# A change to a kernel

A Trainium2 kernel in Tile for eight cores. Each change is traced through the code before it is run; then its result is given, and at the end why.

## The inputs

From the reference program:

~~~python
kernel_name = 'mk_xattn_ffn_d1_seqx_r8_216fbb'
~~~

The reference program's inputs, by name, type and shape, before any split over the cores:

~~~text
x: bfloat16 [32, 64, 256]
ctx_2048: bfloat16 [32, 64, 256]
L0_ffn_gate_w: bfloat16 [8, 256]
L0_ffn_gate_bias: bfloat16 [8]
L0_ffn_shared_gw: bfloat16 [704, 256]
L0_ffn_shared_dw: bfloat16 [256, 352]
L0_ffn_up_w: bfloat16 [8, 352, 256]
L0_ffn_down_w: bfloat16 [8, 256, 176]
~~~

## The kernel

This version passes the check below. Lines that stand in the diff are not repeated here, as marked.

~~~python
# ... lines 1 to 4 stand in the diff
from concourse.libnrt import (
    PhysicalAddress,
    get_dma_mask_from_physical,
    logical_to_physical_core_id,
)
from concourse.masks import make_identity
F32 = mybir.dt.float32
BF = mybir.dt.bfloat16
FH = mybir.dt.float16
ACT = mybir.ActivationFunctionType
OP = mybir.AluOpType
AX = mybir.AxisListType
ET = mybir.EngineType
SHARD = ("core_a", "core_b", "hbm")
def input_shard_spec():
    return {"x": (SHARD, None, None), "ctx_2048": (SHARD, None, None)}
def kernel(tc, ins, outs):
    nc = tc.nc
    ins = {k: v[(slice(None),) * len(v.shape)] for k, v in ins.items()}
    out = outs[0][:, :, :]
    P = 128
    with (
        tc.sbuf_pool(name="const", bufs=1) as cp,
# ... lines 28 to 34 stand in the diff
    gate_w, gate_b = ins["L0_ffn_gate_w"], ins["L0_ffn_gate_bias"]
    sgw, sdw = ins["L0_ffn_shared_gw"], ins["L0_ffn_shared_dw"]
# ... lines 37 to 54 stand in the diff
        for s in range(2):
            nc.sync.dma_start(out=own_n[:, s, :], in_=upw[:, bass.ds(pid * 16 + 176 * s, 16), :])
        for q in range(2):
            nc.sync.dma_start(
                out=own_d[:, q, :].rearrange("p (e i) -> p e i", e=8),
                in_=dnw[:, q * 128 : (q + 1) * 128, bass.ds(pid * 16, 16)].rearrange("e c i -> c e i"),
            )
        sg_nat = cp.tile([P, 2, 2, 256], BF, name="sg_nat")
        sg_nat2 = cp.tile([96, 2, 256], BF, name="sg_nat2")
        sgr = sgw.rearrange("(s h) c -> h s c", s=2)
        nc.sync.dma_start(
            out=sg_nat[:].rearrange("p s k c -> p s (k c)"),
            in_=sgw.rearrange("(s h) c -> s (h c)", s=2)[:, : 256 * 256].rearrange("s (p f) -> p s f", p=P),
        )
        nc.sync.dma_start(out=sg_nat2[:], in_=sgr[256:352])
        lup = cp.tile([P, 2, 3, 256], BF, name="lup")
        for s in range(2):
            nc.sync.dma_start(
                out=lup[:, s].rearrange("p k c -> p (k c)"),
                in_=upw[:, 176 * s + 128 : 176 * s + 176, :].rearrange("e (i k) c -> e i (k c)", k=3),
            )
        ldn = cp.tile([P, 2, 8, 48], BF, name="ldn")
        for q in range(2):
# ... lines 78 to 309 stand in the diff
                if kind == "L":
                    return luT[:, idx, s, q * 128 : (q + 1) * 128]
# ... lines 312 to 427 stand in the diff
                    rank = arm.logical % 8
                    node = arm.node_id_4
                    base = arm.logical - rank
                    phys = [logical_to_physical_core_id(base + r, node) for r in range(8)]
                    if rank == 0:
                        total = sum(
                            bin(get_dma_mask_from_physical(phys[r], phys[0])).count("1") for r in range(1, 8)
                        )
                        cc.wait_entry_barrier(synchronizes=[recv[t][:]])
                        cc.wait_inc(cc.sems[t], total, acquire=[recv[t][:]])
                        nc.sync.dma_start(out=oview[t], in_=recv[t][:])
                    else:
                        pa = PhysicalAddress.from_phys(phys[0], node_id=node)
                        cc.remote_dma(
                            recv[t][:, rank, :], recv[t][:, 0, :], remote_sem=cc.sems[t],
                            pid=pa.pnc, routing_id=pa.rid,
                            dma_engine_mask=get_dma_mask_from_physical(phys[rank], phys[0]),
                        )
~~~

## The check

Each version is built for the chip and then run in the instruction-level simulator with its race detector on. The run must end, and the outputs must be finite and agree with the reference within bounds. A version can fail by a data race, a semaphore race, a deadlock, NaN or inf, wrong values, a read of memory that it has not written, or a refusal by the build. The simulator fills memory that was never written with NaN and refuses most reads of bytes that still belong to an earlier tile. Tile gives a tile its slot at its first write; tiles of one tag take their slots in the order in which the code first writes them, while other ready work may be reordered; a deadlock over slots is found when the kernel is built. The race detector takes semaphore waits and drains, with what follows from them, as order. Queue order serves between TensorE's matmuls and transposes, except in the row-tile case below; on another engine it does not order a compute instruction's write after an earlier compute instruction's read, whatever the distance. It also counts as data races, when nothing orders them, two engines on one PSUM bank and 32-partition quadrant, reads included; two matmuls from different row tiles of one tiling mode into one bank and quadrant; and two Pool instructions in which different Q7 cores both read or both write the same 16 partitions, the cores being counted from each operand's start partition. A wait on an engine's compute instruction covers its earlier compute instructions. Most reads of SBUF or PSUM bytes last written under another tensor's name are refused, padding included.

## Change 1, to the kernel above

~~~diff
--- before.py
+++ after.py
@@ -1,4 +1,3 @@
-import math
 import concourse.bass as bass
 import concourse.tile as tile
 from concourse import mybir
@@ -28,7 +27,7 @@
         tc.sbuf_pool(name="work", bufs=2) as wp,
         tc.psum_pool(name="ps", bufs=1) as pp,
     ):
-        with tc.manual_schedule():
+        if True:
             _body(tc, nc, ins, out, cp, wp, pp)
 def _body(tc, nc, ins, out, cp, wp, pp):
     x, ctx = ins["x"], ins["ctx_2048"]
@@ -37,18 +36,28 @@
     upw, dnw = ins["L0_ffn_up_w"], ins["L0_ffn_down_w"]
     P = 128
     if True:
+        head = tc.manual_schedule()
+        head.__enter__()
         idf = cp.tile([P, P], F32, name="idf")
         make_identity(nc, idf[:])
         idb = cp.tile([P, P], BF, name="idb")
         nc.vector.tensor_copy(idb[:], idf[:])
+        tiny = cp.tile([P, 1], F32, name="tiny")
+        nc.gpsimd.memset(tiny[:], 1e-30)
         mhalf = cp.tile([P, 1], F32, name="mhalf")
         nc.gpsimd.memset(mhalf[:], -0.5)
-        rec_e = cp.tile([P, 8], F32, name="rec_e")
-        nc.gpsimd.memset(rec_e[:], math.exp(-1.0))
+        g_nat = cp.tile([8, 256], BF, name="g_nat")
+        bias_b = cp.tile([P, 8], BF, name="bias_b")
+        nc.gpsimd.dma_start(out=g_nat[:], in_=gate_w)
+        nc.gpsimd.dma_start(out=bias_b[:], in_=gate_b.partition_broadcast(P))
         xt = cp.tile([P, 2, 256], BF, name="xt")
         ct = cp.tile([P, 2, 256], BF, name="ct")
-        nc.scalar.dma_start(out=xt[:], in_=x.flatten_outer_dims().rearrange("(t p) c -> p t c", p=P))
+        xv = x.flatten_outer_dims().rearrange("(t p) c -> p t c", p=P)
+        nc.sync.dma_start(out=xt[:, 0, :], in_=xv[:, 0, :])
+        nc.scalar.dma_start(out=xt[:, 1, :], in_=xv[:, 1, :])
         nc.scalar.dma_start(out=ct[:], in_=ctx.flatten_outer_dims().rearrange("(t p) c -> p t c", p=P))
+        sd_nat = cp.tile([P, 2, 352], BF, name="sd_nat")
+        nc.scalar.dma_start(out=sd_nat[:], in_=sdw.rearrange("(q p) h -> p q h", q=2))
         pid = nc.sync.partition_id()
         own_n = cp.tile([P, 2, 256], BF, name="own_n")
         own_d = cp.tile([P, 2, 128], BF, name="own_d")
@@ -78,232 +87,269 @@
             nc.sync.dma_start(
                 out=ldn[:, q], in_=dnw[:, q * 128 : (q + 1) * 128, 128:176].rearrange("e c i -> c e i")
             )
-        sd_nat = cp.tile([P, 2, 352], BF, name="sd_nat")
-        nc.sync.dma_start(out=sd_nat[:], in_=sdw.rearrange("(q p) h -> p q h", q=2))
-        g_nat = cp.tile([8, 256], BF, name="g_nat")
-        bias_b = cp.tile([P, 8], BF, name="bias_b")
         mine = cp.tile([P, 3, 256], BF, name="mine")
         wall = cp.tile([P, 8, 3, 256], BF, name="wall")
         recv = [cp.tile([P, 8, 256], BF, name=f"recv{t}") for t in range(2)]
         with tc.collective(
             replica_groups=[list(range(8))], shared_outs=[wall[:]] + [r[:] for r in recv], sems=3
         ) as cc:
-            nc.gpsimd.dma_start(out=g_nat[:], in_=gate_w)
-            nc.gpsimd.dma_start(out=bias_b[:], in_=gate_b.partition_broadcast(P))
             def ptile(n, name, rows=P):
                 return pp.tile([rows, n, 2, 128], BF, name=name, tag="tr", bufs=3)
             def f32v(ap):
                 return ap.bitcast(F32)
+            def evac(eng, dst, src):
+                if eng == "a":
+                    nc.scalar.copy(dst, src)
+                else:
+                    nc.vector.tensor_copy(dst, src)
             st1 = wp.tile([P, 2, 6], F32, name="st1")
             mv1 = wp.tile([P, 2, 2], F32, name="mv1")
             ve1 = wp.tile([P, 2], F32, name="ve1")
             rs1 = wp.tile([P, 2], F32, name="rs1")
             xc = [wp.tile([P, 256], F32, name="xc") for _ in range(2)]
-            qn = []
-            def ln1_stats(t):
+            qh = [wp.tile([P, 256], FH, name="qh") for _ in range(2)]
+            ql = [wp.tile([P, 256], FH, name="ql") for _ in range(2)]
+            def bn(t):
                 nc.vector.bn_stats(st1[:, t], xt[:, t, :])
+            def ag(t):
                 nc.vector.bn_aggr(mv1[:, t], st1[:, t])
-                nc.vector.tensor_scalar(ve1[:, t : t + 1], mv1[:, t, 1:2], 1e-5, 256.0, OP.add, OP.mult)
+            def rs(t):
                 nc.gpsimd.tensor_tensor(rs1[:, t : t + 1], ve1[:, t : t + 1], mhalf[:], op=OP.pow)
-            def ln1_center(t):
-                nc.vector.tensor_scalar(xc[t][:], xt[:, t, :], mv1[:, t, 0:1], None, OP.subtract)
-            def ln1_apply(t):
-                qh = wp.tile([P, 256], FH, name="qh")
-                nc.vector.tensor_scalar(qh[:], xc[t][:], rs1[:, t : t + 1], None, OP.mult)
-                ql = wp.tile([P, 256], FH, name="ql")
+            def ve(t):
+                nc.vector.tensor_scalar(ve1[:, t : t + 1], mv1[:, t, 1:2], 1e-5, None, OP.add)
+            def xcen(t):
+                nc.vector.tensor_scalar(xc[t][:], xt[:, t, :], mv1[:, t, 0:1], 1.0 / 16, OP.subtract, OP.mult)
+            def qhi(t):
+                nc.vector.tensor_scalar(qh[t][:], xc[t][:], rs1[:, t : t + 1], None, OP.mult)
+            def qha(t):
+                nc.scalar.activation(qh[t][:], xc[t][:], ACT.Copy, scale=rs1[:, t : t + 1])
+            def qlo(t):
                 nc.vector.scalar_tensor_tensor(
-                    ql[:], xc[t][:], rs1[:, t : t + 1], qh[:], OP.mult, OP.subtract
-                )
-                qn.append((qh, ql))
-            pown = ptile(3, "pown")
-            def own_up():
+                    ql[t][:], xc[t][:], rs1[:, t : t + 1], qh[t][:], OP.mult, OP.subtract
+                )
+            tr = {}
+            def ownT():
+                tr["pown"] = ptile(2, "pown")
                 for s in range(2):
                     for q in range(2):
-                        nc.tensor.transpose(pown[:, s, q, :], own_n[:, s, q * 128 : (q + 1) * 128], idb[:])
-            def own_down():
-                for q in range(2):
-                    nc.tensor.transpose(pown[:, 2, q, :], own_d[:, q, :], idb[:])
-                nc.scalar.copy(f32v(mine[:]), f32v(pown[:].rearrange("p n q m -> p n (q m)")))
-                return cc.remote_dma_broadcast_einops(
+                        nc.tensor.transpose(tr["pown"][:, s, q, :], own_n[:, s, q * 128 : (q + 1) * 128], idb[:])
+            def own(eng):
+                evac(eng, f32v(mine[:, 0:2]), f32v(tr["pown"][:, 0:2].rearrange("p n q m -> p n (q m)")))
+            def owndT():
+                tr["pownd"] = ptile(1, "pownd")
+                for q in range(2):
+                    nc.tensor.transpose(tr["pownd"][:, 0, q, :], own_d[:, q, :], idb[:])
+            def ownd(eng):
+                evac(eng, f32v(mine[:, 2:3]), f32v(tr["pownd"][:].rearrange("p n q m -> p n (q m)")))
+            def send():
+                tr["inc"] = cc.remote_dma_broadcast_einops(
                     wall[:].rearrange("p r n m -> p r (n m)"), mine[:].rearrange("p n m -> p (n m)"),
                     remote_sem=cc.sems[2], repeat="R p f -> S p R f",
                 )
+            def wait():
+                cc.wait_inc(cc.sems[2], tr["inc"], acquire=[wall[:]])
             gT = cp.tile([P, 2, 8], F32, name="gT")
             bias_f = cp.tile([P, 8], F32, name="bias_f")
-            def gate_prep():
-                pg = pp.tile([P, 2, 8], BF, name="pg", tag="tr", bufs=3)
-                for q in range(2):
-                    nc.tensor.transpose(pg[:, q, :], g_nat[:, q * 128 : (q + 1) * 128], idb[:8, :8])
-                nc.scalar.copy(gT[:], pg[:])
+            cT = cp.tile([P, 2, 2, 128], BF, name="cT")
+            def gateT():
+                tr["pg"] = pp.tile([P, 2, 8], BF, name="pg", tag="tr", bufs=3)
+                for q in range(2):
+                    nc.tensor.transpose(tr["pg"][:, q, :], g_nat[:, q * 128 : (q + 1) * 128], idb[:8, :8])
+            def gate(eng):
+                evac(eng, gT[:], tr["pg"][:])
+            def biasf():
                 nc.gpsimd.tensor_copy(bias_f[:], bias_b[:])
-            cT = cp.tile([P, 2, 2, 128], BF, name="cT")
-            def ctx_prep():
-                pct = ptile(2, "pct")
+            def ctxT():
+                tr["pct"] = ptile(2, "pct")
                 for t in range(2):
                     for k in range(2):
-                        nc.tensor.transpose(pct[:, t, k, :], ct[:, t, k * 128 : (k + 1) * 128], idb[:])
-                nc.scalar.copy(f32v(cT[:]), f32v(pct[:]))
+                        nc.tensor.transpose(tr["pct"][:, t, k, :], ct[:, t, k * 128 : (k + 1) * 128], idb[:])
+            def ctxe(eng):
+                evac(eng, f32v(cT[:]), f32v(tr["pct"][:]))
             sgT = cp.tile([P, 3, 2, 256], BF, name="sgT")
             luT = cp.tile([P, 3, 2, 256], BF, name="luT")
-            sdT = cp.tile([P, 2, 256], BF, name="sdT")
-            sdT2 = cp.tile([96, 256], BF, name="sdT2")
+            sdT = cp.tile([P, 3, 256], BF, name="sdT")
             ldT = cp.tile([P, 3, 256], BF, name="ldT")
             ldp = cp.tile([P, 2, 3, 128], BF, name="ldp")
-            def evac(eng, dst, src):
-                if eng == "act":
-                    nc.scalar.copy(dst, src)
-                elif eng == "pool":
-                    nc.gpsimd.tensor_copy(dst, src)
-                else:
-                    nc.vector.tensor_copy(dst, src)
-            def ld_perm():
+            def ldperm():
                 for q in range(2):
                     nc.gpsimd.tensor_copy(
                         ldp[:, q].rearrange("p k (e i) -> p k e i", e=8),
                         ldn[:, q].rearrange("p e (i k) -> p k e i", k=3),
                     )
-            def piece_sg(k, eng):
-                ps = ptile(2, "ps")
+            def sgt(k):
+                ps = tr["sg", k] = ptile(2, "ps")
                 M = 128 if k < 2 else 96
                 for s in range(2):
                     for q in range(2):
                         src = sg_nat[:, s, k, q * 128 : (q + 1) * 128] if k < 2 else sg_nat2[:, s, q * 128 : (q + 1) * 128]
                         nc.tensor.transpose(ps[:, s, q, :M], src, idb[:M, :M])
+            def sge(k, eng):
+                M = 128 if k < 2 else 96
                 evac(
                     eng,
                     f32v(sgT[:, k]).rearrange("p s (q m) -> p s q m", q=2)[:, :, :, : M // 2],
-                    f32v(ps[:])[:, :, :, : M // 2],
-                )
-            def piece_lu(k, eng):
-                ps = ptile(2, "ps")
+                    f32v(tr["sg", k][:])[:, :, :, : M // 2],
+                )
+            def lut(k):
+                ps = tr["lu", k] = ptile(2, "ps")
                 for s in range(2):
                     for q in range(2):
                         nc.tensor.transpose(ps[:, s, q, :], lup[:, s, k, q * 128 : (q + 1) * 128], idb[:])
-                evac(eng, f32v(luT[:, k]), f32v(ps[:].rearrange("p s q m -> p s (q m)")))
-            def piece_sd(eng):
-                ps = ptile(3, "ps")
+            def lue(k, eng):
+                evac(eng, f32v(luT[:, k]), f32v(tr["lu", k][:].rearrange("p s q m -> p s (q m)")))
+            def sdt():
+                ps = tr["sd"] = ptile(3, "ps")
                 for k in range(2):
                     for q in range(2):
                         nc.tensor.transpose(ps[:, k, q, :], sd_nat[:, q, k:256:2], idb[:])
                 for q in range(2):
                     nc.tensor.transpose(ps[:96, 2, q, :], sd_nat[:, q, 256:352], idb[:])
-                evac(eng, f32v(sdT[:]), f32v(ps[:, 0:2].rearrange("p s q m -> p s (q m)")))
-                evac(eng, f32v(sdT2[:]), f32v(ps[:96, 2].rearrange("p q m -> p (q m)")))
-            def piece_ld(eng):
-                ps = ptile(3, "ps")
+            def sde(eng):
+                evac(eng, f32v(sdT[:, 0:2]), f32v(tr["sd"][:, 0:2].rearrange("p s q m -> p s (q m)")))
+                evac(eng, f32v(sdT[:96, 2]), f32v(tr["sd"][:96, 2].rearrange("p q m -> p (q m)")))
+            def ldt():
+                ps = tr["ld"] = ptile(3, "ps")
                 for k in range(3):
                     for q in range(2):
                         nc.tensor.transpose(ps[:, k, q, :], ldp[:, q, k, :], idb[:])
-                evac(eng, f32v(ldT[:]), f32v(ps[:].rearrange("p s q m -> p s (q m)")))
-            scs, As = {}, {}
+            def lde(eng):
+                evac(eng, f32v(ldT[:]), f32v(tr["ld"][:].rearrange("p s q m -> p s (q m)")))
             av = pp.tile([P, 2, 256], F32, name="av", tag="acc", bufs=1)
-            def step_scores(t):
-                sc = [pp.tile([P, 2, 256], F32, name="sc", tag="mm", bufs=4) for _ in range(2)]
-                for i in range(2):
-                    for k in range(2):
-                        for b in range(2):
-                            rows = slice(64 * b, 64 * b + 64)
-                            nc.tensor.matmul(
-                                sc[b][:, k, :], ct[rows, t, k * 128 : (k + 1) * 128], qn[t][i][rows, :],
-                                start=i == 0 and k == 0, stop=i == 1 and k == 1,
-                            )
-                for b in range(2):
-                    scs[t, b] = sc[b]
-            def step_max(t, b):
-                nm = wp.tile([P, 2], F32, name="nm", bufs=4)
-                nc.vector.tensor_reduce(nm[:], scs[t, b][:], axis=AX.X, op=OP.max, negate=True)
-                scs[t, b] = (scs[t, b], nm)
-            def step_exp(t, b):
-                sc, nm = scs[t, b]
-                E = wp.tile([P, 2, 256], F32, name="E", bufs=4)
-                sm = wp.tile([P, 2], F32, name="sm", bufs=4)
+            scs, nms, Es, sms, rcs, cTs = {}, {}, {}, {}, {}, {}
+            def warm(n):
+                for _ in range(n):
+                    nc.tensor.matmul(
+                        av[:, 1, :], idb[:], sg_nat[:, 0].rearrange("p k c -> p (k c)")[:, 0:256],
+                        start=True, stop=True,
+                    )
+            def sc(t, i):
+                if i == 0:
+                    for b in range(2):
+                        scs[t, b] = pp.tile([P, 2, 256], F32, name="sc", tag="mm", bufs=4)
                 for k in range(2):
-                    nc.scalar.activation(
-                        E[:, k, :], sc[:, k, :], ACT.Exp, bias=nm[:, k : k + 1], scale=1.0,
-                        accum_out=sm[:, k : k + 1],
+                    for b in range(2):
+                        rows = slice(64 * b, 64 * b + 64)
+                        nc.tensor.matmul(
+                            scs[t, b][:, k, :], ct[rows, t, k * 128 : (k + 1) * 128], (qh, ql)[i][t][rows, :],
+                            start=i == 0 and k == 0, stop=i == 1 and k == 1,
+                        )
+            def mx(t, b, k):
+                if (t, b) not in nms:
+                    nms[t, b] = wp.tile([P, 2], F32, name="nm", bufs=4)
+                nc.vector.tensor_reduce(nms[t, b][:, k : k + 1], scs[t, b][:, k, :], axis=AX.X, op=OP.max, negate=True)
+            def mxs(t, b):
+                nms[t, b] = wp.tile([P, 2], F32, name="nm", bufs=4)
+                nc.vector.tensor_reduce(nms[t, b][:], scs[t, b][:], axis=AX.X, op=OP.max, negate=True)
+            def ex(t, b, k):
+                if (t, b) not in Es:
+                    Es[t, b] = wp.tile([P, 2, 256], FH, name="E", bufs=4)
+                    sms[t, b] = wp.tile([P, 2], F32, name="sm", bufs=4)
+                nc.scalar.activation(
+                    Es[t, b][:, k, :], scs[t, b][:, k, :], ACT.Exp, bias=nms[t, b][:, k : k + 1], scale=1.0,
+                    accum_out=sms[t, b][:, k : k + 1],
+                )
+            def rc(t, b):
+                rcs[t, b] = wp.tile([P, 2], F32, name="rc", bufs=4)
+                nc.vector.reciprocal(rcs[t, b][:], sms[t, b][:])
+            def cts(t, b):
+                cTs[t, b] = wp.tile([P, 2, 64], FH, name="cTs", bufs=4)
+                nc.vector.tensor_tensor(
+                    cTs[t, b][:], cT[:, t, :, 64 * b : 64 * b + 64],
+                    rcs[t, b][:].unsqueeze(2).to_broadcast([P, 2, 64]), op=OP.mult,
+                )
+            def avm(t, b):
+                for k in range(2):
+                    nc.tensor.matmul(
+                        av[64 * b : 64 * b + 64, t, :], cTs[t, b][:, k, :], Es[t, b][:, k, :],
+                        start=k == 0, stop=k == 1,
                     )
-                scs[t, b] = (E, sm)
-            def step_A(t, b):
-                E, sm = scs[t, b]
-                rc = wp.tile([P, 2], F32, name="rc", bufs=4)
-                nc.vector.reciprocal(rc[:], sm[:])
-                A = wp.tile([P, 2, 256], FH, name="A", bufs=4)
-                for k in range(2):
-                    nc.vector.tensor_scalar(A[:, k, :], E[:, k, :], rc[:, k : k + 1], None, OP.mult)
-                As[t, b] = A
-            def step_av(t, b):
-                rows = slice(64 * b, 64 * b + 64)
-                for k in range(2):
-                    nc.tensor.matmul(av[rows, t, :], cT[:, t, k, rows], As[t, b][:, k, :], start=k == 0, stop=k == 1)
-            x2s, mvs, rss, xTbs, webs, rts, xTfs = {}, {}, {}, {}, {}, {}, {}
-            def ln2_stats(t):
-                x2 = cp.tile([P, 256], F32, name=f"x2_{t}")
-                nc.vector.tensor_tensor(x2[:], av[:, t, :], xt[:, t, :], op=OP.add)
-                x2s[t] = x2
-                st = wp.tile([P, 6], F32, name="st")
-                mvs[t] = wp.tile([P, 2], F32, name="mv")
-                nc.vector.bn_stats(st[:], x2[:])
-                nc.vector.bn_aggr(mvs[t][:], st[:])
-                ve = wp.tile([P, 1], F32, name="ve")
-                nc.vector.tensor_scalar(ve[:], mvs[t][:, 1:2], 1e-5, None, OP.add)
-                rss[t] = wp.tile([P, 1], F32, name="rs")
-                nc.gpsimd.tensor_tensor(rss[t][:], ve[:], mhalf[:], op=OP.pow)
-            def ln2_b(t):
-                xnb = wp.tile([P, 256], BF, name="xnb")
-                nc.vector.tensor_scalar(xnb[:], x2s[t][:], mvs[t][:, 0:1], rss[t][:], OP.subtract, OP.mult)
-                pb = pp.tile([P, 2, 128], BF, name="pb", tag="tr", bufs=3)
-                for q in range(2):
-                    nc.tensor.transpose(pb[:, q, :], xnb[:, q * 128 : (q + 1) * 128], idb[:])
-                xTbs[t] = cp.tile([P, 2, 128], BF, name=f"xTb{t}")
-                nc.vector.tensor_copy(f32v(xTbs[t][:]), f32v(pb[:]))
-            def ln2_f(t):
-                xn = wp.tile([P, 2, 128], F32, name="xn")
+            x2s = [cp.tile([P, 256], F32, name=f"x2_{t}") for t in range(2)]
+            st2 = [cp.tile([P, 6], F32, name=f"st2_{t}") for t in range(2)]
+            mv2 = [cp.tile([P, 2], F32, name=f"mv2_{t}") for t in range(2)]
+            vs2 = [cp.tile([P, 1], F32, name=f"ve2_{t}") for t in range(2)]
+            rs2 = [cp.tile([P, 1], F32, name=f"rs2_{t}") for t in range(2)]
+            xc2 = [cp.tile([P, 256], F32, name=f"xc2_{t}") for t in range(2)]
+            xns = [cp.tile([P, 256], F32, name=f"xn_{t}") for t in range(2)]
+            xnbs = [cp.tile([P, 256], BF, name=f"xnb_{t}") for t in range(2)]
+            xTfs = [cp.tile([P, 2, 128], F32, name=f"xTf_{t}") for t in range(2)]
+            xTbs = [cp.tile([P, 2, 128], BF, name=f"xTb_{t}") for t in range(2)]
+            rts, pbs = {}, {}
+            def x2(t):
+                nc.vector.tensor_tensor(x2s[t][:], av[:, t, :], xt[:, t, :], op=OP.add)
+            def bn2(t):
+                nc.vector.bn_stats(st2[t][:], x2s[t][:])
+            def ag2(t):
+                nc.vector.bn_aggr(mv2[t][:], st2[t][:])
+            def rs2p(t):
+                nc.gpsimd.tensor_tensor(rs2[t][:], vs2[t][:], mhalf[:], op=OP.pow)
+            def ve2(t):
+                nc.vector.tensor_scalar(vs2[t][:], mv2[t][:, 1:2], 1e-5, None, OP.add)
+            def xcen2(t):
+                nc.vector.tensor_scalar(xc2[t][:], x2s[t][:], mv2[t][:, 0:1], None, OP.subtract)
+            def xna(t):
+                nc.scalar.activation(xns[t][:], xc2[t][:], ACT.Copy, scale=rs2[t][:])
+            def xnd(t):
+                nc.vector.tensor_scalar(xns[t][:], x2s[t][:], mv2[t][:, 0:1], rs2[t][:], OP.subtract, OP.mult)
+            def xnb(t):
+                nc.vector.tensor_scalar(xnbs[t][:], x2s[t][:], mv2[t][:, 0:1], rs2[t][:], OP.subtract, OP.mult)
+            def rtT(t):
+                rts[t] = pp.tile([P, 512], F32, name="rt", tag="tr", bufs=3)
+                for q in range(2):
+                    nc.tensor.transpose(rts[t][:, q * 128 : (q + 1) * 128], xns[t][:, q * 128 : (q + 1) * 128], idf[:])
+            def xTf(t, eng):
+                evac(eng, xTfs[t][:].rearrange("p q m -> p (q m)"), rts[t][:, 0:256])
+            def pbT(t):
+                pbs[t] = pp.tile([P, 2, 128], BF, name="pb", tag="tr", bufs=3)
+                for q in range(2):
+                    nc.tensor.transpose(pbs[t][:, q, :], xnbs[t][:, q * 128 : (q + 1) * 128], idb[:])
+            def xTb(t, eng):
+                if t in pbs:
+                    evac(eng, f32v(xTbs[t][:]), f32v(pbs[t][:]))
+                else:
+                    evac(eng, xTbs[t][:].rearrange("p q m -> p (q m)"), rts[t][:, 0:256])
+            rsl = [cp.tile([P, 8], F32, name=f"rsl_{t}") for t in range(2)]
+            zls = [cp.tile([P, 8], F32, name=f"zl_{t}") for t in range(2)]
+            rzs = [cp.tile([P, 8], F32, name=f"rz_{t}") for t in range(2)]
+            scr = [cp.tile([P, 8], F32, name=f"scr_{t}") for t in range(2)]
+            sbs = [cp.tile([P, 8], F32, name=f"sb_{t}") for t in range(2)]
+            m8s = [cp.tile([P, 8], F32, name=f"m8_{t}") for t in range(2)]
+            wsl = [cp.tile([P, 8], F32, name=f"wsl_{t}") for t in range(2)]
+            wsm = [cp.tile([P, 1], F32, name=f"wsm_{t}") for t in range(2)]
+            wrs = [cp.tile([P, 1], F32, name=f"wr_{t}") for t in range(2)]
+            wxs = [cp.tile([P, 8, 16], BF, name=f"wx_{t}") for t in range(2)]
+            webs = [cp.tile([P, 128], BF, name=f"web_{t}") for t in range(2)]
+            def lg(t):
+                for q in range(2):
+                    nc.tensor.matmul(rts[t][:, 256:264], xTfs[t][:, q, :], gT[:, q, :], start=q == 0, stop=q == 1)
+            def rsil(t):
+                nc.scalar.activation(rsl[t][:], rts[t][:, 256:264], ACT.Silu, bias=tiny[:])
+            def zl(t):
+                nc.vector.tensor_scalar(zls[t][:], rts[t][:, 256:264], 1e-30, None, OP.add)
+            def rz(t):
+                nc.vector.reciprocal(rzs[t][:], zls[t][:])
+            def sig(t):
+                nc.vector.tensor_tensor(scr[t][:], rsl[t][:], rzs[t][:], op=OP.mult)
+            def sb(t):
+                nc.vector.tensor_tensor(sbs[t][:], scr[t][:], bias_f[:], op=OP.add)
+            def m8(t):
+                nc.vector.max(m8s[t][:], sbs[t][:])
+            def wsel(t):
+                nc.vector.scalar_tensor_tensor(
+                    wsl[t][:], sbs[t][:], m8s[t][:, 1:2], scr[t][:], OP.is_ge, OP.mult, accum_out=wsm[t][:]
+                )
+            def wr(t):
+                nc.vector.reciprocal(wrs[t][:], wsm[t][:])
+            def wex(t):
                 nc.vector.tensor_scalar(
-                    xn[:].rearrange("t q p -> t (q p)"), x2s[t][:], mvs[t][:, 0:1], rss[t][:], OP.subtract, OP.mult
-                )
-                rt = pp.tile([P, 512], F32, name="rt", tag="tr", bufs=3)
-                rts[t] = rt
-                for q in range(2):
-                    nc.tensor.transpose(rt[:, q * 128 : (q + 1) * 128], xn[:, q, :], idf[:])
-                xTf = wp.tile([P, 2, 128], F32, name="xTf")
-                nc.scalar.copy(xTf[:].rearrange("p q m -> p (q m)"), rt[:, 0:256])
-                xTfs[t] = xTf
-            def route(t):
-                rt = rts[t]
-                pl = rt[:, 256:264]
-                for q in range(2):
-                    nc.tensor.matmul(pl, xTfs[t][:, q, :], gT[:, q, :], start=q == 0, stop=q == 1)
-                ex = wp.tile([P, 8], F32, name="ex")
-                if t == 0:
-                    nc.scalar.activation(ex[:], pl, ACT.Exp, scale=-1.0)
-                else:
-                    zl = wp.tile([P, 8], F32, name="zl")
-                    nc.vector.tensor_copy(zl[:], pl)
-                    nc.gpsimd.tensor_tensor(ex[:], rec_e[:], zl[:], op=OP.pow)
-                s1 = wp.tile([P, 8], F32, name="s1")
-                nc.vector.tensor_scalar(s1[:], ex[:], 1.0, None, OP.add)
-                scr = wp.tile([P, 8], F32, name="scr")
-                nc.vector.reciprocal(scr[:], s1[:])
-                sb = wp.tile([P, 8], F32, name="sb")
-                nc.vector.tensor_tensor(sb[:], scr[:], bias_f[:], op=OP.add)
-                m8 = wp.tile([P, 8], F32, name="m8")
-                nc.vector.max(m8[:], sb[:])
-                wsel = wp.tile([P, 8], F32, name="wsel")
-                wsum = wp.tile([P, 1], F32, name="wsum")
-                nc.vector.scalar_tensor_tensor(
-                    wsel[:], sb[:], m8[:, 1:2], scr[:], OP.is_ge, OP.mult, accum_out=wsum[:]
-                )
-                wr = wp.tile([P, 1], F32, name="wr")
-                nc.vector.reciprocal(wr[:], wsum[:])
-                wex = wp.tile([P, 8, 16], BF, name="wex")
-                nc.vector.tensor_scalar(
-                    wex[:], wsel[:].unsqueeze(2).to_broadcast([P, 8, 16]), wr[:], None, OP.mult
-                )
-                pw = rt[:, 384:512]
-                nc.tensor.matmul(pw, wex[:].rearrange("p a b -> p (a b)"), idb[:], start=True, stop=True)
-                web = cp.tile([P, 128], BF, name=f"web{t}")
-                nc.scalar.copy(web[:], pw)
-                webs[t] = web
+                    wxs[t][:], wsl[t][:].unsqueeze(2).to_broadcast([P, 8, 16]), wrs[t][:], None, OP.mult
+                )
+            def webT(t):
+                nc.tensor.matmul(
+                    rts[t][:, 384:512], wxs[t][:].rearrange("p a b -> p (a b)"), idb[:], start=True, stop=True
+                )
+            def web(t, eng):
+                evac(eng, webs[t][:], rts[t][:, 384:512])
             def up_lhs(kind, idx, s, q):
                 if kind == "S":
                     return sgT[:, idx, 1 - s, q * 128 : q * 128 + (128 if idx < 2 else 96)]
@@ -312,116 +358,90 @@
                 return wall[:, idx, s, q * 128 : (q + 1) * 128]
             def dn_rhs(kind, idx):
                 if kind == "S":
-                    return sdT[:, idx, :] if idx < 2 else sdT2[:]
+                    return sdT[: 128 if idx < 2 else 96, idx, :]
                 if kind == "L":
                     return ldT[:, idx, :]
                 return wall[:, idx, 2, :]
-            groups = [
-                [("S", 0), ("S", 1), ("S", 2)],
-                [("L", 0), ("L", 1), ("L", 2)],
-                [("R", 0), ("R", 1), ("R", 2), ("R", 3)],
-                [("R", 4), ("R", 5), ("R", 6), ("R", 7)],
-            ]
-            accs = {}
-            def ffn_up(t, gi):
-                grp = groups[gi]
+            S = [("S", i) for i in range(3)]
+            L = [("L", i) for i in range(3)]
+            R = [("R", i) for i in range(8)]
+            groups = {0: [S, L, R[0:4], R[4:8]], 1: [S[0:2], L, R[0:4], R[4:6], R[6:8], S[2:3]]}
+            accs, gs, us, sgs, sws, hs = {}, {}, {}, {}, {}, {}
+            def parts(grp):
                 n = len(grp)
-                pgt = pp.tile([P, n, 128], F32, name="pgt", tag="mm", bufs=4)
-                put = pp.tile([P, n, 128], F32, name="put", tag="mm", bufs=4)
-                for s, pt in ((0, pgt), (1, put)):
-                    for ci, (kind, idx) in enumerate(grp):
-                        M = 96 if (kind, idx) == ("S", 2) else 128
-                        for q in range(2):
-                            nc.tensor.matmul(
-                                pt[:M, ci, :], up_lhs(kind, idx, s, q), xTbs[t][:, q, :],
-                                start=q == 0, stop=q == 1,
-                            )
-                sg = wp.tile([P, n, 128], BF, name="sg", bufs=3)
-                h = wp.tile([P, n, 128], BF, name="h", bufs=3)
-                if gi == 0:
-                    for sl, M in ((slice(0, 2), 128), (slice(2, 3), 96)):
-                        nc.scalar.activation(sg[:M, sl, :], pgt[:M, sl, :], ACT.Silu)
-                        nc.vector.tensor_tensor(h[:M, sl, :], sg[:M, sl, :], put[:M, sl, :], op=OP.mult)
-                else:
-                    nc.scalar.activation(sg[:], pgt[:], ACT.Silu)
-                    sw = wp.tile([P, n, 128], BF, name="sw", bufs=3)
-                    nc.vector.tensor_tensor(
-                        sw[:], sg[:], webs[t][:].unsqueeze(1).to_broadcast([P, n, 128]), op=OP.mult
-                    )
-                    nc.vector.tensor_tensor(h[:], sw[:], put[:], op=OP.mult)
-                return h
-            def ffn_down(t, gi, h):
-                grp = groups[gi]
-                if gi == 0 and t == 0:
+                if grp[-1] == ("S", 2):
+                    return ([(slice(0, n - 1), 128)] if n > 1 else []) + [(slice(n - 1, n), 96)]
+                return [(slice(0, n), 128)]
+            def up(t, g, s):
+                grp = groups[t][g]
+                pt = (gs, us)[s][t, g] = pp.tile([P, len(grp), 128], F32, name="up", tag="mm", bufs=4)
+                for ci, (kind, idx) in enumerate(grp):
+                    M = 96 if (kind, idx) == ("S", 2) else 128
+                    for q in range(2):
+                        nc.tensor.matmul(
+                            pt[:M, ci, :], up_lhs(kind, idx, s, q), xTbs[t][:, q, :], start=q == 0, stop=q == 1
+                        )
+            def silu(t, g):
+                grp = groups[t][g]
+                sgs[t, g] = wp.tile([P, len(grp), 128], BF, name="sg", bufs=4)
+                for sl, M in parts(grp):
+                    nc.scalar.activation(sgs[t, g][:M, sl, :], gs[t, g][:M, sl, :], ACT.Silu)
+            def wmul(t, g, eng):
+                n = len(groups[t][g])
+                sws[t, g] = wp.tile([P, n, 128], BF, name="sw", bufs=4)
+                eng.tensor_tensor(
+                    sws[t, g][:], sgs[t, g][:], webs[t][:].unsqueeze(1).to_broadcast([P, n, 128]), op=OP.mult
+                )
+            def hmul(t, g):
+                grp = groups[t][g]
+                src = sws.get((t, g), sgs[t, g])
+                hs[t, g] = wp.tile([P, len(grp), 128], BF, name="h", bufs=4)
+                for sl, M in parts(grp):
+                    nc.vector.tensor_tensor(hs[t, g][:M, sl, :], src[:M, sl, :], us[t, g][:M, sl, :], op=OP.mult)
+            first, last = {}, {}
+            def down(t, g):
+                grp = groups[t][g]
+                if not accs:
                     accs[0] = pp.tile([P, 2, 256], F32, name="acc", tag="acc", bufs=1)
                 for ci, (kind, idx) in enumerate(grp):
                     M = 96 if (kind, idx) == ("S", 2) else 128
                     nc.tensor.matmul(
-                        accs[0][:, t, :], h[:M, ci, :], dn_rhs(kind, idx),
-                        start=gi == 0 and ci == 0, stop=gi == 3 and ci == len(grp) - 1,
+                        accs[0][:, t, :], hs[t, g][:M, ci, :], dn_rhs(kind, idx),
+                        start=g == first[t] and ci == 0, stop=g == last[t] and ci == len(grp) - 1,
                     )
-            def final_add(t):
+            def fin(t):
                 nc.vector.tensor_tensor(recv[t][:, 0, :], accs[0][:, t, :], x2s[t][:], op=OP.add)
-            ln1_stats(0)
-            ln1_center(0)
-            ln1_stats(1)
-            ln1_apply(0)
-            ctx_prep()
-            own_up()
-            step_scores(0)
-            own_inc = own_down()
-            ln1_center(1)
-            ln1_apply(1)
-            step_max(0, 0)
-            step_scores(1)
-            step_exp(0, 0)
-            step_max(0, 1)
-            step_exp(0, 1)
-            gate_prep()
-            piece_sg(0, "act")
-            step_max(1, 0)
-            step_A(0, 0)
-            step_av(0, 0)
-            step_exp(1, 0)
-            step_max(1, 1)
-            step_A(0, 1)
-            step_av(0, 1)
-            step_exp(1, 1)
-            piece_sg(1, "act")
-            piece_sg(2, "act")
-            ln2_stats(0)
-            ld_perm()
-            piece_lu(0, "act")
-            step_A(1, 0)
-            step_av(1, 0)
-            ln2_b(0)
-            ln2_f(0)
-            step_A(1, 1)
-            step_av(1, 1)
-            piece_lu(1, "act")
-            piece_lu(2, "act")
-            route(0)
-            ln2_stats(1)
-            piece_sd("act")
-            piece_ld("act")
-            ln2_b(1)
-            ln2_f(1)
-            hs = {}
-            hs[0, 0] = ffn_up(0, 0)
-            hs[0, 1] = ffn_up(0, 1)
-            route(1)
-            cc.wait_inc(cc.sems[2], own_inc, acquire=[wall[:]])
-            order = [(t, gi) for t in range(2) for gi in range(4)]
-            for n, (t, gi) in enumerate(order):
-                if n > 1:
-                    hs[t, gi] = ffn_up(t, gi)
-                if n > 0:
-                    pt, pg_ = order[n - 1]
-                    ffn_down(pt, pg_, hs[pt, pg_])
-                    if pg_ == 3:
-                        final_add(pt)
-            ffn_down(1, 3, hs[1, 3])
-            final_add(1)
+            order = """
+                bn_0 ag_0 ve_0 rs_0 bn_1 xcen_0 ag_1 qhi_0 ve_1 ctxT warm_4 xcen_1 sc_0_0 qlo_0 rs_1 sc_0_1
+                qha_1 qlo_1 sc_1_0 sc_1_1 mx_0_0_0 owndT mx_0_0_1 mx_1_1_1 ctxe_a ownT ex_0_0_0 mx_1_1_0
+                ex_0_0_1 mx_1_0_0 rc_0_0 mx_1_0_1 cts_0_0 ownd_a sgt_0 ex_1_1_1 own_a mxs_0_1 ex_1_0_0 ex_1_0_1
+                gateT rc_1_0 sgt_1 ex_1_1_0 ex_0_1_0 ex_0_1_1 avm_0_0 rc_1_1 cts_1_0 cts_1_1 sge_0_a gate_a
+                sge_1_a rc_0_1 avm_1_0 avm_1_1 cts_0_1 lut_2 avm_0_1 x2_1 bn2_1 sgt_2 lut_0 biasf x2_0 ag2_1
+                send lue_2_a ve2_1 bn2_0 sge_2_a rs2p_1 ag2_0 wait lut_1 ve2_0 rs2p_0 sdt xnd_1 lue_0_a lue_1_a
+                xnd_0 rtT_1 rtT_0 sde_v xTb_1_a xTf_1_a G_1_3 ldperm lg_1 xTb_0_v zl_1 G_0_3 rz_1 xTf_0_a lg_0
+                G_1_2 silu_1_3 rsil_1 silu_0_3 rsil_0 G_0_2 sig_1 G_1_0 zl_0 sb_1 rz_0 m8_1 sig_0 wsel_1 sb_0
+                G_1_1 wr_1 silu_1_2 m8_0 wsel_0 wex_1 wr_0 silu_0_2 G_0_0 webT_1 wex_0 web_1_v silu_1_0 G_1_4
+                silu_1_1 webT_0 wmul_1_2 wmul_1_3 web_0_a ldt U_1_2 wmul_0_2 silu_0_0 hmul_1_2 silu_1_4 G_0_1
+                U_0_2 silu_0_1 U_0_0 wmul_0_3 wmul_0_1 U_0_3 hmul_0_2 hmul_0_0 hmul_0_3 U_0_1 wmul_1_1 U_1_1
+                lde_v down_0_2 down_0_0 hmul_0_1 wmul_1_4 down_0_3 down_1_2 down_0_1 G_1_5 hmul_1_1 U_1_3 U_1_5
+                fin_0 U_1_4 hmul_1_3 silu_1_5 U_1_0 down_1_1 hmul_1_4 hmul_1_5 hmul_1_0 down_1_3 down_1_4
+                down_1_5 down_1_0 fin_1
+            """.split()
+            for t in range(2):
+                ds = [o for o in order if o.startswith(f"down_{t}_")]
+                first[t], last[t] = int(ds[0].split("_")[2]), int(ds[-1].split("_")[2])
+            fns = dict(locals())
+            for o in order:
+                name, *args = o.split("_")
+                if name == "G" or name == "U":
+                    up(int(args[0]), int(args[1]), "GU".index(name))
+                elif name == "wmulp":
+                    wmul(int(args[0]), int(args[1]), nc.gpsimd)
+                elif name == "wmul":
+                    wmul(int(args[0]), int(args[1]), nc.vector)
+                else:
+                    fns[name](*[int(v) if v.isdigit() else v for v in args])
+            head.__exit__(None, None, None)
             oview = out.flatten_outer_dims().rearrange("(r t p) c -> t p r c", r=8, t=2)
             for t in range(2):
                 for arm in tc.SwitchCoreId([ET.Pool, ET.SP], n=256):
~~~

### Trace

1. Hunks in order.
   - `import math` goes.
   - `with tc.manual_schedule()` around `_body` becomes `if True`. `head = tc.manual_schedule()` is entered by hand at the start of `_body` and left before the tail.
   - `rec_e` goes and `tiny` (1e-30) arrives. `g_nat`, `bias_b` and `sd_nat` load earlier, and `xt` loads in two halves.
   - `pown` splits into `pown` (2 blocks) and `pownd` (1 block), tag `tr`, bufs 3.
   - LN1 moves its 1/16 into `xcen`. `E` becomes fp16, and the softmax reciprocal moves into `cTs`.
   - `sdT2` folds into `sdT[:, 2]`. Four `warm` matmuls write `av[:, 1, :]`.
   - Routing uses silu(z)/z.
   - Groups for t=1 become six. `sg`, `sw` and `h` take bufs 4, and `up` tiles use tag `mm`, bufs 4.
   - A string `order` fixes the emission order.

2. Names. `math` was used only by the removed `rec_e`. `fns = dict(locals())` must not hold a variable that shadows a function. The variables `x`, `ct`, `t`, `s`, `S`, `L`, `R`, `ds`, `o` do not equal any token's function name. "G" and "U" go to `up`. This closes.

3. LN1 arithmetic. Before: (256(var+eps))^-0.5 = rstd/16. Now `xcen` multiplies by 1/16 and `rs` gives rstd, so `qh` and `ql` are the same product. The tokens `ve_0 rs_0 ... xcen_0 ag_1 qhi_0` write before they read, and `qha_1` follows `rs_1`. Values agree.

4. Attention. `cts` scales `cT[:, t, k, 64b:64b+64]` by `rc[:, k]`, and `E[:, k, :]` has the same 128 partitions, so A is refactored without loss. Both operands are fp16. `warm` reads `sg_nat[:, 0]`, DMA-written in full, and starts each group with `start=True`. `avm` later starts its own groups, each pair of k back to back, so no open group has its bits cleared by another.

5. Gate. silu(z+1e-30)/(z+1e-30) is the sigmoid. `rsil` is an ACT read and `zl` a DVE read of `rts[t][:, 256:264]`, one bank. Both are accesses to one tile, and Tile orders any same-bank pair of two engines within a tensor. No conflict.

6. `sdT[:96, 2]` is written by `sde` and read as `sdT[:96, 2, :]`; the 32 rows below are never read. Closed by `dn_rhs`.

7. `wall`: does a read precede the wait? The tokens run `send ... wait ... G_1_3`, and `mine` is filled by `own_a` and `ownd_a` before `send`. Every wall read follows.

8. Slots of tag `tr` (3). First writes: ctxT, owndT, ownT, sgt_0, gateT, sgt_1, lut_2, sgt_2, lut_0, lut_1, sdt, rtT_1, rtT_0, ldt. The 4th follows `ctxe_a`, the 5th `ownd_a`, the 6th `own_a`; the 7th to 9th follow sge_0, gate, sge_1. lut_1 follows lue_2 and sdt follows sge_2. rtT_1 and rtT_0 follow lue_0 and lue_1, and ldt follows `sde_v`. Each release stands earlier in the string.

9. Slots of tag `mm` (4). First, the four `sc` tiles, all read by `ex` before G_1_3. Then G13, G03, G12, G02, G10 (after silu_1_3), G11 (silu_0_3), G00 (silu_1_2), G14 (silu_0_2), U12 (silu_1_0), G01 (silu_1_1), U02 (silu_0_0), U00 (silu_1_4), U03 (hmul_1_2), U01 (silu_0_1), U11 (hmul_0_2), G15 (hmul_0_0), U13 (hmul_0_3), U15 (hmul_0_1), U14 (hmul_1_1), U10 (silu_1_5). By itself this tag is consistent.

10. Slots of tag `sg`: `wp.tile([P, len(grp), 128], BF, name="sg", bufs=4)`. Shapes differ, but the tag is the name, so four slots serve ten tiles. `silu` writes in this order: 13, 03, 12, 02, 10, 11, 00, 14, 01, 15. Who frees each? `wmul` reads `sgs` for routed and leftover groups. `hmul` reads it for 0_0, 1_0 and 1_5 through `sws.get((t, g), sgs[t, g])`.

11. The fifth write is `silu_1_0`, placed after `web_1_v`. At that place 13, 03, 12, 02 are live, and their readers `wmul_1_2 wmul_1_3` stand further on. Is that already a cycle? If all instructions are issued in strict code order, across the engines, yes. If only each engine's queue is fixed, DVE can go on: `wmul_1_2` needs `web_1_v` and silu_1_2, both earlier, then `wmul_1_3` runs. Two slots come free, and silu_1_0 and silu_1_1 take them. The lenient reading survives here and is continued.

12. Lenient reading, next trips. ACT: `web_0_a`, `silu_0_0`, `silu_1_4`, `silu_0_1`. DVE: `wmul_0_2`, `hmul_1_2`, `wmul_0_3`, `wmul_0_1`, then `hmul_0_2`, `hmul_0_0`, `hmul_0_3`, `wmul_1_1`.
    - silu_0_0 (7th) takes the slot freed by wmul_0_2. Live: 03, 10, 11, 00.
    - silu_1_4 (8th) takes the slot freed by wmul_0_3, which waits behind hmul_1_2. That needs U_1_2, whose `mm` slot silu_1_0 freed. Live: 10, 11, 00, 14.
    - silu_0_1 (9th) needs one of those four freed. 00 is freed by `hmul_0_0`, 11 by `wmul_1_1`, 14 by `wmul_1_4`, 10 by `hmul_1_0`.
    - Every one of these stands after `wmul_0_1` on DVE, and `wmul_0_1` reads `sgs[0, 1]`, which silu_0_1 writes.

    ACT waits for DVE and DVE waits for ACT. Count: eight written, four released before `wmul_0_1`, four slots, ninth wanted.

13. Could the order give way? `head = tc.manual_schedule()` is entered before all these instructions and left after the loop over `order`, so the emission order is the schedule, and DVE may not lift `hmul_0_0` over `wmul_0_1`. How that context behaves inside is not printed. The string has every sign of being a hand-fixed order.

14. Remaining places. `sw` (4): the fifth, wmul_0_1, follows hmul_1_2; wmul_1_1 follows hmul_0_2; wmul_1_4 follows hmul_0_3. `h` (4): the fifth, hmul_0_1, follows down_0_2. hmul_1_1 (6th) follows down_0_0, hmul_1_3 (7th) follows down_0_3 and down_1_2. Later, hmul_1_4 follows down_1_1, but hmul_1_0 is the tenth: live before it are 13, 14, 15, with 01 and 11 freed, so one slot is free. `acc`: down_0_2 follows x2_0 and x2_1, the last readers of `av`. These hold.

15. Weighing. Data flow, PSUM accumulation and the other tags trace clean. The `sg` tag with four buffers does not fit the order: strict code order across the engines already stalls at `silu_1_0`, and fixed engine queues stall at `silu_0_1` against `wmul_0_1`. Both lead to the same failure, a slot deadlock that the build would report before any run. The only doubt is whether the manual schedule leaves freedom to reorder. The forecast is a deadlock.

Verdict before the run: it deadlocks (chance of passing: 10 in 100).

### Result

The version deadlocked.

~~~text
concourse.bass_interp.DeadlockException: Deadlock detected!
Tile sg_533 (needed by I-534, InstActivation from kernel.py::388) is waiting for a slot of tag 'sg' (without tag= or offset=, a tile's tag is its name) of pool 'work' (bufs=4); all of that tag's slots are held by sg_477, sg_484, sg_510, sg_515.
Tile up_562 (needed by I-563, InstMatmult from kernel.py::381) is waiting for a slot of tag 'mm' of pool 'ps' (bufs=4); all of that tag's slots are held by up_517, up_524, up_535, up_546.
If the tiles on a line above must be live at the same time, raise bufs= for their tag or give some of them another tag.
Core 0, ins I-545, InstTensorTensor from kernel.py::392 deadlocked waiting for instruction I-534, InstActivation from kernel.py::388 to complete in instruction I-545
Core 0, ins I-556, InstTensorTensor from kernel.py::400 deadlocked waiting for instruction I-545, InstTensorTensor from kernel.py::392 to start in instruction I-556
Core 0, ins I-558, InstTensorTensor from kernel.py::400 deadlocked waiting for instruction I-556, InstTensorTensor from kernel.py::400 to start in instruction I-558
Core 0, ins I-559, InstTensorTensor from kernel.py::400 deadlocked waiting for instruction I-556, InstTensorTensor from kernel.py::400 to start in instruction I-559
Core 0, ins I-564, InstMatmult from kernel.py::381 deadlocked waiting for instruction I-563, InstMatmult from kernel.py::381 to start in instruction I-564
Core 0, ins I-565, InstMatmult from kernel.py::381 deadlocked waiting for instruction I-564, InstMatmult from kernel.py::381 to start in instruction I-565
Core 0, ins I-566, InstMatmult from kernel.py::381 deadlocked waiting for instructio
~~~

## Trying a fix

Step 12 found it. `sg_533` is silu_0_1; `sg_477`, `sg_484`, `sg_510`, `sg_515` are silu_1_0, silu_1_1, silu_0_0, silu_1_4; I-545 is wmul_0_1. `up_562`, U_0_1's tile, only follows. The message is cut. A fifth `sg` slot lets silu_0_1 follow wmul_0_3.

~~~diff
--- before.py
+++ after.py
@@ -384,5 +384,5 @@
             def silu(t, g):
                 grp = groups[t][g]
-                sgs[t, g] = wp.tile([P, len(grp), 128], BF, name="sg", bufs=4)
+                sgs[t, g] = wp.tile([P, len(grp), 128], BF, name="sg", bufs=5)
                 for sl, M in parts(grp):
                     nc.scalar.activation(sgs[t, g][:M, sl, :], gs[t, g][:M, sl, :], ACT.Silu)
@@ -424,5 +424,5 @@
                 silu_1_1 webT_0 wmul_1_2 wmul_1_3 web_0_a ldt U_1_2 wmul_0_2 silu_0_0 hmul_1_2 silu_1_4 G_0_1
                 U_0_2 silu_0_1 U_0_0 wmul_0_3 wmul_0_1 U_0_3 hmul_0_2 hmul_0_0 hmul_0_3 U_0_1 wmul_1_1 U_1_1
-                lde_v down_0_2 down_0_0 hmul_0_1 wmul_1_4 down_0_3 down_1_2 down_0_1 G_1_5 hmul_1_1 U_1_3 U_1_5
+                lde_v down_0_2 down_0_0 hmul_0_1 wmul_1_4 down_0_3 down_0_1 down_1_2 G_1_5 hmul_1_1 U_1_3 U_1_5
                 fin_0 U_1_4 hmul_1_3 silu_1_5 U_1_0 down_1_1 hmul_1_4 hmul_1_5 hmul_1_0 down_1_3 down_1_4
                 down_1_5 down_1_0 fin_1
~~~

With five slots the ninth `sg` tile needs four releases, and wmul_0_3 gives the fourth before wmul_0_1. The slot costs 1 KiB per partition. The deadlock hid a second fault: `down_1_2` starts a group in the bank of `acc` and clears its written-bits, so `down_0_1` would overwrite token tile 0's sum. Swapping the two closes that group first; `hmul_0_1` needs only down_0_2's slot, so no cycle arises. Numerical bounds of the new routing remain the doubt. Chance of passing: 77 in 100.

The patched version passed the check.

The run confirms that the two hunks together pass; it was not run on a chip. It does not show that the swap of `down_0_1` and `down_1_2` was needed: five `sg` slots without the swap were never tried, so the second fault rests on the code. The patch cures the deadlock and keeps the change. It gives up one more `sg` buffer and the chance for `down_1_2` to run while `down_0_1` still waits. No other place to mend shows.

## Why change 1 failed

A tile needs a free slot at its first write, and the check states that rule. Before the change, `ffn_up` wrote each `sg` tile and issued its reader in the same call.

The second rule is in the Trainium skill's page "PSUM — Partial Sum Buffer": a starting matmul clears the written-bits of the whole bank on its quadrants. Before the change, all downs of t=0 stood before those of t=1.

On a chip. The build stops while the instructions are being ordered, so no program exists and nothing reaches a chip.

The trace in hindsight. Step 12 decided it. Its count, "eight written, four released before `wmul_0_1`", and its live set 10, 11, 00, 14 agree with the message.

Step 15 is false in "PSUM accumulation and the other tags trace clean". `accs[0]` is `[P, 2, 256]` F32, which is 2048 bytes per partition and one bank. The order has `down_0_3 down_1_2 down_0_1`, so the bank held an open group for t=0 when `down_1_2` started another. On a chip that would give wrong values; step 14 looked only at the slot. The patched version closes the group of t=0 first.

Step 13 rested on the unprinted inside of `manual_schedule`. The result shows that the stall came past `silu_1_0`, so strict code order across the engines, which step 11 also weighed, is not how instructions are issued.

To carry over. When a fixed instruction order is rewritten over a tag with few slots, count the tiles written against those released before each reader on the other queue. Where two accumulation groups interleave in one PSUM bank, also check what each start flag clears.
